# VectorE slot schedule: when the gate-times-softplus product of the first tile is issued

A Trainium2 kernel in raw Bass, reviewed for correctness before it was run.

## The reference

~~~python
import numpy as np
import jax
import jax.numpy as jnp
def _softmax(x, axis=-1):
    return jax.nn.softmax(x, axis=axis)
def _gelu(x):
    return jax.nn.gelu(x, approximate=True)
def _silu(x):
    return jax.nn.silu(x)
def _sigmoid(x):
    return jax.nn.sigmoid(x)
def _layernorm(x, axis=-1, eps=1e-05):
    m = jnp.mean(x, axis=axis, keepdims=True)
    v = jnp.var(x, axis=axis, keepdims=True)
    return (x - m) / jnp.sqrt(v + eps)
def _scatter_add(tgt, idx, src, axis=0):
    return tgt.at[idx].add(src)
def _segment_sum(src, seg, n):
    return jax.ops.segment_sum(src, seg, n)
kernel_name = 'mk_audio_tower_d1_tok_audfeat1024_r4_b6c59b'
def setup_inputs(seed: int=0):
    np.random.seed(seed)
    _w = jnp.asarray
    def _rec_inputs():
        import jax
        import jax.numpy as jnp
        _rk = jax.random.key(seed)
        x = 0.00021031 + 1.00007 * jax.random.normal(jax.random.fold_in(_rk, 1), (8, 750, 256), jnp.float32)
        return x
    x = _rec_inputs()
    def _L0_tok_setup():
        import jax, jax.numpy as jnp
        import numpy as np
        DIM = 256
        SEGMENT_SIZE = 256
        DILATION_RATE = 2
        key = jax.random.key(seed)
        x = jax.random.normal(key, (4, 2048, DIM), dtype=jnp.float32)
        return {'x': x}
    _L0_tok_all = _L0_tok_setup()
    _L0_tok_in = {k: v for k, v in _L0_tok_all.items() if k in ()}
    del _L0_tok_all
    def _L0_attn_setup():
        import jax, jax.numpy as jnp
        import numpy as np
        DIM = 256
        def _circ_conv(x, key):
            D = x.shape[-1]
            return jnp.fft.irfft(jnp.fft.rfft(x, axis=-1) * jnp.fft.rfft(key), n=D, axis=-1)
        def _circ_corr(x, key):
            D = x.shape[-1]
            return jnp.fft.irfft(jnp.fft.rfft(x, axis=-1) * jnp.conj(jnp.fft.rfft(key)), n=D, axis=-1)
        key = jax.random.key(seed)
        k0, k1, k2 = jax.random.split(key, 3)
        B, T, D = (4, 512, DIM)
        x = jax.random.normal(k0, (B, T, D), dtype=jnp.float32)
        bind_key = jax.random.normal(k1, (D,), dtype=jnp.float32) * 0.02
        unbind_key = jax.random.normal(k2, (D,), dtype=jnp.float32) * 0.02
        gate = jnp.ones((1,), dtype=jnp.float32)
        decay = jnp.asarray(0.9, dtype=jnp.float32)
        return {'x': x, 'bind_key': bind_key, 'unbind_key': unbind_key, 'gate': gate, 'decay': decay}
    _L0_attn_all = _L0_attn_setup()
    _L0_attn_in = {k: v for k, v in _L0_attn_all.items() if k in ('bind_key', 'unbind_key', 'gate', 'decay')}
    del _L0_attn_all
    def _L0_ffn_setup():
        import jax, jax.numpy as jnp
        import numpy as np
        B, N, D = (4, 1024, 256)
        E, K, H, ITERS = (8, 2, 64, 2)
        DT = 0.1
        C = 2 * D
        def _gelu(x):
            return jax.nn.gelu(x, approximate=False)
        def _inl(ctrl, xs, vs, mu):
            a, b, g = jnp.split(ctrl, 3, axis=-1)
            v_next = jax.nn.sigmoid(a) * vs - jax.nn.softplus(b) * (xs - mu)
            x_next = xs + DT * jax.nn.sigmoid(g) * v_next
            return (x_next, v_next)
        def _experts(ctx, idx, w1, b1, w2, b2):
            out = jnp.zeros((ctx.shape[0], w2.shape[2]), ctx.dtype)
            for e in range(E):
                h = _gelu(ctx @ w1[e] + b1[e])
                o = h @ w2[e] + b2[e]
                out = out + jnp.where((idx == e)[:, None], o, jnp.float32(0))
            return out
        def _forward(x, integration_weight, mu, router_w1, router_b1, router_w2, router_b2, halt_w1, halt_b1, halt_w2, halt_b2, expert_w1, expert_b1, expert_w2, expert_b2, shared_w1, shared_b1, shared_w2, shared_b2, shared_weight, refine_w1, refine_b1, refine_w2, refine_b2):
            b, n, d = x.shape
            xf = x.reshape(b * n, d)
            logits = _gelu(xf @ router_w1 + router_b1) @ router_w2 + router_b2
            probs = jax.nn.softmax(logits, axis=-1)
            topk_p, topk_i = jax.lax.top_k(probs, K)
            topk_p = topk_p / jnp.sum(topk_p, axis=-1, keepdims=True)
            flat_idx = topk_i.reshape(-1)
            flat_w = topk_p.reshape(-1, 1)
            v = jnp.zeros_like(xf)
            integrated = xf
            for _ in range(ITERS):
                ctx = jnp.concatenate([integrated, v], axis=-1)
                shared_ctrl = _gelu(ctx @ shared_w1 + shared_b1) @ shared_w2 + shared_b2
                x_sh, v_sh = _inl(shared_ctrl, integrated, v, mu)
                sw = jax.nn.sigmoid(shared_weight)
                ctx_e = jnp.repeat(ctx, K, axis=0)
                x_e = jnp.repeat(integrated, K, axis=0)
                v_e = jnp.repeat(v, K, axis=0)
                ctrl = _experts(ctx_e, flat_idx, expert_w1, expert_b1, expert_w2, expert_b2)
                x_r, v_r = _inl(ctrl, x_e, v_e, mu)
                x_r = (x_r * flat_w).reshape(-1, K, d).sum(axis=1)
                v_r = (v_r * flat_w).reshape(-1, K, d).sum(axis=1)
                x_next = sw * x_sh + (1.0 - sw) * x_r
                v_next = sw * v_sh + (1.0 - sw) * v_r
                halt = jax.nn.sigmoid(_gelu(integrated @ halt_w1 + halt_b1) @ halt_w2 + halt_b2)
                integrated = integrated + halt * (x_next - integrated)
                v = v + halt * (v_next - v)
            refined = _gelu(integrated @ refine_w1 + refine_b1) @ refine_w2 + refine_b2
            out = xf + integration_weight * refined
            return out.reshape(b, n, d)
        key = jax.random.key(seed)
        ks = jax.random.split(key, 12)
        rn = lambda k, s, sc=0.02: jax.random.normal(k, s, dtype=jnp.float32) * sc
        z = lambda s: jnp.zeros(s, jnp.float32)
        return {'x': jax.random.normal(ks[0], (B, N, D), dtype=jnp.float32), 'integration_weight': jnp.full((D,), 0.5, jnp.float32), 'mu': z((D,)), 'router_w1': rn(ks[1], (D, D // 4)), 'router_b1': z((D // 4,)), 'router_w2': rn(ks[2], (D // 4, E)), 'router_b2': z((E,)), 'halt_w1': rn(ks[3], (D, D // 4)), 'halt_b1': z((D // 4,)), 'halt_w2': rn(ks[4], (D // 4, 1)), 'halt_b2': z((1,)), 'expert_w1': rn(ks[5], (E, C, H)), 'expert_b1': z((E, H)), 'expert_w2': rn(ks[6], (E, H, 3 * D)), 'expert_b2': z((E, 3 * D)), 'shared_w1': rn(ks[7], (C, H)), 'shared_b1': z((H,)), 'shared_w2': rn(ks[8], (H, 3 * D)), 'shared_b2': z((3 * D,)), 'shared_weight': jnp.float32(0.5), 'refine_w1': rn(ks[9], (D, 2 * D)), 'refine_b1': z((2 * D,)), 'refine_w2': rn(ks[10], (2 * D, D)), 'refine_b2': z((D,))}
    _L0_ffn_all = _L0_ffn_setup()
    _L0_ffn_in = {k: v for k, v in _L0_ffn_all.items() if k in ('integration_weight', 'mu', 'router_w1', 'router_b1', 'router_w2', 'router_b2', 'halt_w1', 'halt_b1', 'halt_w2', 'halt_b2', 'expert_w1', 'expert_b1', 'expert_w2', 'expert_b2', 'shared_w1', 'shared_b1', 'shared_w2', 'shared_b2', 'shared_weight', 'refine_w1', 'refine_b1', 'refine_w2', 'refine_b2')}
    del _L0_ffn_all
    return {'x': x, 'L0_attn_bind_key': _L0_attn_in['bind_key'], 'L0_attn_unbind_key': _L0_attn_in['unbind_key'], 'L0_attn_gate': _L0_attn_in['gate'], 'L0_attn_decay': _L0_attn_in['decay'], 'L0_ffn_integration_weight': _L0_ffn_in['integration_weight'], 'L0_ffn_mu': _L0_ffn_in['mu'], 'L0_ffn_router_w1': _L0_ffn_in['router_w1'], 'L0_ffn_router_b1': _L0_ffn_in['router_b1'], 'L0_ffn_router_w2': _L0_ffn_in['router_w2'], 'L0_ffn_router_b2': _L0_ffn_in['router_b2'], 'L0_ffn_halt_w1': _L0_ffn_in['halt_w1'], 'L0_ffn_halt_b1': _L0_ffn_in['halt_b1'], 'L0_ffn_halt_w2': _L0_ffn_in['halt_w2'], 'L0_ffn_halt_b2': _L0_ffn_in['halt_b2'], 'L0_ffn_expert_w1': _L0_ffn_in['expert_w1'], 'L0_ffn_expert_b1': _L0_ffn_in['expert_b1'], 'L0_ffn_expert_w2': _L0_ffn_in['expert_w2'], 'L0_ffn_expert_b2': _L0_ffn_in['expert_b2'], 'L0_ffn_shared_w1': _L0_ffn_in['shared_w1'], 'L0_ffn_shared_b1': _L0_ffn_in['shared_b1'], 'L0_ffn_shared_w2': _L0_ffn_in['shared_w2'], 'L0_ffn_shared_b2': _L0_ffn_in['shared_b2'], 'L0_ffn_shared_weight': _L0_ffn_in['shared_weight'], 'L0_ffn_refine_w1': _L0_ffn_in['refine_w1'], 'L0_ffn_refine_b1': _L0_ffn_in['refine_b1'], 'L0_ffn_refine_w2': _L0_ffn_in['refine_w2'], 'L0_ffn_refine_b2': _L0_ffn_in['refine_b2']}
def reference(x, L0_attn_bind_key, L0_attn_unbind_key, L0_attn_gate, L0_attn_decay, L0_ffn_integration_weight, L0_ffn_mu, L0_ffn_router_w1, L0_ffn_router_b1, L0_ffn_router_w2, L0_ffn_router_b2, L0_ffn_halt_w1, L0_ffn_halt_b1, L0_ffn_halt_w2, L0_ffn_halt_b2, L0_ffn_expert_w1, L0_ffn_expert_b1, L0_ffn_expert_w2, L0_ffn_expert_b2, L0_ffn_shared_w1, L0_ffn_shared_b1, L0_ffn_shared_w2, L0_ffn_shared_b2, L0_ffn_shared_weight, L0_ffn_refine_w1, L0_ffn_refine_b1, L0_ffn_refine_w2, L0_ffn_refine_b2):
    import jax
    import jax.numpy as jnp
    def _L0_tok_ref(x):
        import jax, jax.numpy as jnp
        import numpy as np
        DIM = 256
        SEGMENT_SIZE = 256
        DILATION_RATE = 2
        B, S, D = x.shape
        pad = -S % SEGMENT_SIZE
        x = jnp.pad(x, ((0, 0), (0, pad), (0, 0)))
        x = x.reshape(B, -1, SEGMENT_SIZE, D)
        x = x[:, :, ::DILATION_RATE, :]
        q = k = v = x
        scale = 1.0 / jnp.sqrt(jnp.asarray(D, dtype=x.dtype))
        scores = jnp.einsum('bsqd,bskd->bsqk', q, k) * scale
        probs = jax.nn.softmax(scores, axis=-1)
        attn = jnp.einsum('bsqk,bskd->bsqd', probs, v)
        return attn.reshape(B, -1, D)
    def _L0_attn_ref(x, bind_key, unbind_key, gate, decay):
        import jax, jax.numpy as jnp
        import numpy as np
        DIM = 256
        def _circ_conv(x, key):
            D = x.shape[-1]
            return jnp.fft.irfft(jnp.fft.rfft(x, axis=-1) * jnp.fft.rfft(key), n=D, axis=-1)
        def _circ_corr(x, key):
            D = x.shape[-1]
            return jnp.fft.irfft(jnp.fft.rfft(x, axis=-1) * jnp.conj(jnp.fft.rfft(key)), n=D, axis=-1)
        B, T, D = x.shape
        bound = _circ_conv(x, bind_key)
        d = jax.nn.sigmoid(decay)
        pos = jnp.arange(T, dtype=x.dtype)
        diff = pos[:, None] - pos[None, :]
        causal = diff >= 0
        decay_matrix = jnp.where(causal, d ** jnp.maximum(diff, 0.0), 0.0)
        hologram = jnp.einsum('ts,bsd->btd', decay_matrix, bound)
        retrieved = _circ_corr(hologram, unbind_key)
        return x + gate * retrieved
    def _L0_ffn_ref(x, integration_weight, mu, router_w1, router_b1, router_w2, router_b2, halt_w1, halt_b1, halt_w2, halt_b2, expert_w1, expert_b1, expert_w2, expert_b2, shared_w1, shared_b1, shared_w2, shared_b2, shared_weight, refine_w1, refine_b1, refine_w2, refine_b2):
        import jax, jax.numpy as jnp
        import numpy as np
        B, N, D = (4, 1024, 256)
        E, K, H, ITERS = (8, 2, 64, 2)
        DT = 0.1
        C = 2 * D
        def _gelu(x):
            return jax.nn.gelu(x, approximate=False)
        def _inl(ctrl, xs, vs, mu):
            a, b, g = jnp.split(ctrl, 3, axis=-1)
            v_next = jax.nn.sigmoid(a) * vs - jax.nn.softplus(b) * (xs - mu)
            x_next = xs + DT * jax.nn.sigmoid(g) * v_next
            return (x_next, v_next)
        def _experts(ctx, idx, w1, b1, w2, b2):
            out = jnp.zeros((ctx.shape[0], w2.shape[2]), ctx.dtype)
            for e in range(E):
                h = _gelu(ctx @ w1[e] + b1[e])
                o = h @ w2[e] + b2[e]
                out = out + jnp.where((idx == e)[:, None], o, jnp.float32(0))
            return out
        def _forward(x, integration_weight, mu, router_w1, router_b1, router_w2, router_b2, halt_w1, halt_b1, halt_w2, halt_b2, expert_w1, expert_b1, expert_w2, expert_b2, shared_w1, shared_b1, shared_w2, shared_b2, shared_weight, refine_w1, refine_b1, refine_w2, refine_b2):
            b, n, d = x.shape
            xf = x.reshape(b * n, d)
            logits = _gelu(xf @ router_w1 + router_b1) @ router_w2 + router_b2
            probs = jax.nn.softmax(logits, axis=-1)
            topk_p, topk_i = jax.lax.top_k(probs, K)
            topk_p = topk_p / jnp.sum(topk_p, axis=-1, keepdims=True)
            flat_idx = topk_i.reshape(-1)
            flat_w = topk_p.reshape(-1, 1)
            v = jnp.zeros_like(xf)
            integrated = xf
            for _ in range(ITERS):
                ctx = jnp.concatenate([integrated, v], axis=-1)
                shared_ctrl = _gelu(ctx @ shared_w1 + shared_b1) @ shared_w2 + shared_b2
                x_sh, v_sh = _inl(shared_ctrl, integrated, v, mu)
                sw = jax.nn.sigmoid(shared_weight)
                ctx_e = jnp.repeat(ctx, K, axis=0)
                x_e = jnp.repeat(integrated, K, axis=0)
                v_e = jnp.repeat(v, K, axis=0)
                ctrl = _experts(ctx_e, flat_idx, expert_w1, expert_b1, expert_w2, expert_b2)
                x_r, v_r = _inl(ctrl, x_e, v_e, mu)
                x_r = (x_r * flat_w).reshape(-1, K, d).sum(axis=1)
                v_r = (v_r * flat_w).reshape(-1, K, d).sum(axis=1)
                x_next = sw * x_sh + (1.0 - sw) * x_r
                v_next = sw * v_sh + (1.0 - sw) * v_r
                halt = jax.nn.sigmoid(_gelu(integrated @ halt_w1 + halt_b1) @ halt_w2 + halt_b2)
                integrated = integrated + halt * (x_next - integrated)
                v = v + halt * (v_next - v)
            refined = _gelu(integrated @ refine_w1 + refine_b1) @ refine_w2 + refine_b2
            out = xf + integration_weight * refined
            return out.reshape(b, n, d)
        return _forward(x, integration_weight, mu, router_w1, router_b1, router_w2, router_b2, halt_w1, halt_b1, halt_w2, halt_b2, expert_w1, expert_b1, expert_w2, expert_b2, shared_w1, shared_b1, shared_w2, shared_b2, shared_weight, refine_w1, refine_b1, refine_w2, refine_b2)
    h = _L0_tok_ref(x)
    h = h + _L0_attn_ref(_layernorm(h, axis=-1), L0_attn_bind_key, L0_attn_unbind_key, L0_attn_gate, L0_attn_decay)
    h = h + _L0_ffn_ref(_layernorm(h, axis=-1), L0_ffn_integration_weight, L0_ffn_mu, L0_ffn_router_w1, L0_ffn_router_b1, L0_ffn_router_w2, L0_ffn_router_b2, L0_ffn_halt_w1, L0_ffn_halt_b1, L0_ffn_halt_w2, L0_ffn_halt_b2, L0_ffn_expert_w1, L0_ffn_expert_b1, L0_ffn_expert_w2, L0_ffn_expert_b2, L0_ffn_shared_w1, L0_ffn_shared_b1, L0_ffn_shared_w2, L0_ffn_shared_b2, L0_ffn_shared_weight, L0_ffn_refine_w1, L0_ffn_refine_b1, L0_ffn_refine_w2, L0_ffn_refine_b2)
    return h
_drawn_inputs = setup_inputs
def setup_inputs(seed=0):
    import zlib
    import numpy as np
    out = dict(_drawn_inputs(seed))
    spreads = {'L0_ffn_integration_weight': (0.5, 0.6),
     'L0_ffn_mu': (0.0, 0.8),
     'L0_ffn_router_b1': (0.0, 2.0),
     'L0_ffn_router_b2': (0.0, 2.0),
     'L0_ffn_halt_b1': (0.0, 2.0),
     'L0_ffn_expert_b1': (0.0, 2.0),
     'L0_ffn_expert_b2': (0.0, 2.0),
     'L0_ffn_shared_b1': (0.0, 2.0),
     'L0_ffn_shared_b2': (0.0, 2.0),
     'L0_ffn_refine_b1': (0.0, 0.8),
     'L0_ffn_refine_b2': (0.0, 0.465)}
    factors = {'L0_ffn_router_w1': 35.096,
     'L0_ffn_router_w2': 25.572,
     'L0_ffn_halt_w1': 8.0,
     'L0_ffn_halt_w2': 8.0,
     'L0_ffn_expert_w1': 29.189,
     'L0_ffn_expert_w2': 25.077,
     'L0_ffn_shared_w1': 8.0,
     'L0_ffn_shared_w2': 8.0,
     'L0_ffn_refine_w1': 4.414,
     'L0_ffn_refine_w2': 4.101}
    for name, (base, spread) in spreads.items():
        noise = np.random.default_rng([zlib.crc32(name.encode()), seed]).standard_normal(out[name].shape)
        drawn = base * np.exp(spread * noise) if base else spread * noise
        out[name] = jnp.asarray(drawn.astype(out[name].dtype))
    for name, factor in factors.items():
        out[name] = (out[name] * factor).astype(out[name].dtype)
    return out
~~~

## The kernel before

This version passed the check below.

Parts that the change does not touch are left out, as marked.

~~~python
import concourse.bass as bass
from concourse import mybir
from contextlib import ExitStack
P = 128
BATCH, SEQ, D = 8, 750, 256
SEG, DIL = 256, 2
NS = -(-SEQ // SEG)
NT = BATCH * NS
TAIL = (SEQ - (NS - 1) * SEG + DIL - 1) // DIL
E, HID, REF = 8, 64, 512
KD = D // P
EC = E * HID // P
PC = EC - 1
ORDER = [1, 2, 3, 4, 5, 6, 0, 7]
REP, NREP = 36, 4
MR = (NREP - 1) * REP + E
BR = 3
NX = 2 * NS
LATE = NT - 3
LN_EPS = 1e-5
_KEPT = [[("ident", P)],
         [("part", 3), ("decay", 1), ("gate", 1), ("sw", 1), ("b1r", 1),
# ... lines 23 to 26 left out
_STAGED = [[("bind", KD * D), ("unbind", KD * D)],
# ... lines 28 to 32 left out
_ALL = sum(_KEPT + _STAGED, [])
# ... lines 34 to 41 left out
OFF = _offsets()
NKEPT, NSTAGED = _columns(_KEPT), _columns(_STAGED)
TAN, RB = BR * BR * D, BR * D
NWORK = NS * (TAN + RB) + 3 * BR * D + 2 * D
# ... lines 46 to 64 left out
PARTS = [slice(0, 2), slice(2, EC)]
ENDS = [slice(0, HID), slice(HID, P)]
def audio_layer(nc, x, turned_x, params, out):
    fp32, f32r, bf16 = mybir.dt.float32, mybir.dt.float32r, mybir.dt.bfloat16
    u32 = mybir.dt.uint32
    ALU, ACT, AX = mybir.AluOpType, mybir.ActivationFunctionType, mybir.AxisListType
    ctx = ExitStack()
    with ctx:
        def sb(name, shape, dt=fp32):
            return ctx.enter_context(nc.sbuf_tensor(name, shape, dt))
        def ps(name, cols):
            return ctx.enter_context(nc.psum_tensor(name, [P, cols], fp32))
        def sem(name):
            return ctx.enter_context(nc.semaphore(name))
# ... lines 79 to 97 left out
        SK = HID + 2
# ... lines 99 to 273 left out
        def _(pool):
            TT = nc.gpsimd.tensor_tensor
# ... lines 276 to 688 left out
        def _(act):
            AF = nc.scalar.activation
# ... lines 691 to 907 left out
                    passed(act, dif_v, f)
                    AF(tw[:, :], dif[:, :], ACT.Tanh, scale=0.5).then_inc(tw_sb, 1)
                    if f.low < 2:
                        spread(f)
                if t.low == 0:
                    softplus_of(m, t)
                if z.exists():
                    softmaxed(z)
                    if z.low == 0:
                        rates()
                if n.exists():
                    unit(n, 1, u2_sb, u2_ps, ctl[0], 3)
                if t.newest():
                    shared_units(t, 0, s2_sb, sh2, sab2, halt2_ps, sl2_v, f.at(1))
                    passed(act, hm2_v, n, per=3)
                    passed(act, gl2_v, n)
                    expert_units(True, False, f.at(1))
                    hi_part(t, 0, f.at(1), gh2_sb, gl2_v)
                if f.exists() and f.low > 1:
                    spread(f)
                if f.low == 0:
                    first_weight()
                if t.newest() or m.exists() and not n.exists():
                    passed(act, rl1_ps, m, back=1)
                    state(x2T, pc, D, m, x2T_ps, x2T_sb)
                if n.exists():
                    unit(n, 2, u2_sb, u2_ps, ctl[1], 3)
                if t.low == 0:
                    act.wait_ge(set_dve, 5)
                    AF(r2[0][:, :, :].rearrange("p c m -> p (c m)"), staged("r2"), ACT.Copy).then_inc(set_act, 1)
            run(slot)
        @block.vector
        def _(dve):
            V = nc.vector
            links = [0]
            def link(ins):
                links[0] += 1
                ins.then_inc(dve_link, 1)
                dve.wait_ge(dve_link, links[0])
            for s in (NS - 1, 2 * NS - 1):
                last = V.memset(xa[s][96:P, :], 0.0)
            last.then_inc(pad_zero, 1)
            V.memset(half, 0.5)
            V.memset(mask[:, :, :], 0.0)
            V.memset(decays[:, :], 1.0)
            V.memset(ones[:, :], 1.0)
            for s in range(NS):
                link(V.memset(w3[s][:, :], 0.0))
            for s in (sab1, sab2):
                V.tensor_copy(s[HID:SK, 1, :], ones[HID:SK, :])
            def rates():
                dve.wait_ge(par_in[1], 16)
                dve.wait_ge(set_act, 1)
                link(V.tensor_scalar(dcol, dcol, 1.0, None, ALU.add))
                link(V.reciprocal(dcol, dcol))
                link(V.tensor_scalar(decays[:, :], decays[:, :], dcol, None, ALU.mult))
            def branch_rates():
                link(V.tensor_scalar(swc, swc, 1.0, None, ALU.add))
                link(V.reciprocal(swc, swc))
                link(V.tensor_scalar(omsw, swc, -1.0, 1.0, ALU.mult, ALU.add))
                V.tensor_scalar(homsw, omsw, 0.5, None, ALU.mult)
                link(V.tensor_scalar(nomsw, omsw, -0.5, None, ALU.mult))
                for s in range(NS):
                    link(V.tensor_copy(w3[s][:, 0:1], swc))
                link(V.tensor_scalar(hb2h, pv("hb2"), 0.5, None, ALU.mult))
            part = [par[:, OFF["part"][0] + i:OFF["part"][0] + i + 1] for i in range(3)]
            def gated_mix():
                dve.wait_ge(set_pe, 2)
                V.tensor_scalar(mix[:, :, :].rearrange("p k m -> p (k m)"), pa[:, :], pv("gate"), None,
                                ALU.mult).then_inc(set_dve, 1)
            def shared_weight_low(ks):
                dve.wait_ge(set_act, 2)
                w2bm = staged("w2b").rearrange("p (k m) -> p k m", k=3)
                for k in ks:
                    last = V.scalar_tensor_tensor(w2b[:, k, :], w2b[:, k, :].bitcast(fp32), part[k], w2bm[:, k, :],
                                                  ALU.mult, ALU.add)
                return last
            def first_weight_low():
                dve.wait_ge(set_act, 5)
                V.tensor_tensor(w1s_x[1][:, :, :, :], w1s[:, 0:KD, :, :], w1s_x[0][:, :, :, :].bitcast(fp32), ALU.subtract)
                V.tensor_tensor(w1e_x[1][:, :, :, :], w1e[:, 0:KD, :, :], w1e_x[0][:, :, :, :].bitcast(fp32),
                                ALU.subtract).then_inc(set_dve, 1)
            def refine_weight():
                dve.wait_ge(stage_in[4], 16)
                r2m = staged("r2").rearrange("p (c m) -> p c m", c=REF // P)
                V.tensor_tensor(r2m, r2m, pv("iw").unsqueeze(1).to_broadcast([P, REF // P, D]),
                                ALU.mult).then_inc(set_dve, 1)
            def routed_weight_low(k):
                dve.wait_ge(set_act, 3)
                last = V.tensor_tensor(w2e[1][:, k, :], staged("w2e").rearrange("p (k m) -> p k m", k=PC)[:, k, :],
                                       w2e[0][:, k, :].bitcast(fp32), ALU.subtract)
                if k == PC - 1:
                    last.then_inc(set_dve, 1)
            def shared_lo(tile, s_sb, sh, sab, done):
                passed(dve, s_sb, tile)
                V.tensor_tensor(sab[HID:P, 0, :], sh[0:HID, :], sab[0:HID, 0, :].bitcast(fp32), ALU.subtract).then_inc(done, 1)
            def mask_hi(tile, j, part, joint, done, read, back):
                passed(dve, read, tile, back=back, per=BR, step=j + 2)
                for i, c in enumerate(PARTS if j == 0 else [slice(0, EC)]):
                    passed(dve, me_sb, tile, per=2, step=i + j + 1)
                    passed(dve, e_sb, joint, per=2, step=i + j + 1)
                    V.tensor_tensor(hm[0][:, j, c, :], ge[:, c, part, :], pairs(tile, j, c), ALU.mult).then_inc(done, 1)
            def end_lo(tile, j, part, gl_v, hi_v, done):
                passed(dve, gl_v, tile)
                passed(dve, hi_v, tile, per=3, step=2 + j)
                r = ENDS[j]
                V.tensor_tensor(hm[0][ENDS[1 - j], j, PC, :], gl[r, PC, part, :], mexp[tile.s][r, 2 * PC + j, :],
                                ALU.mult).then_inc(done, 1)
            def part_lo(tile, part, gh_sb, gl_v, read):
                passed(dve, gh_sb, tile)
                passed(dve, read, tile, back=1, per=3)
                V.tensor_tensor(gl[:, :, part, :], ge[:, :, part, :], gh[:, :, part, :].bitcast(fp32),
                                ALU.subtract).then_inc(gl_v, 1)
            def first_halves(f):
                part_lo(f, 1, gh1_sb, gl1_v, hl1_g)
                passed(dve, tw_sb, f)
                V.tensor_scalar(w3[f.s][:, 1:2], tw[:, :], homsw, homsw, ALU.mult, ALU.add)
                V.tensor_scalar(w3[f.s][:, 2:3], tw[:, :], nomsw, homsw, ALU.mult, ALU.add).then_inc(w3_v, 1)
                passed(dve, w3_v, f)
            def last_refine_lo(o):
                passed(dve, rl2_ps, o, back=1)
                for i in range(2):
                    passed(dve, rgh_sb, o, step=1 + i)
                    c = slice(2 * i, 2 * i + 2)
                    V.tensor_tensor(rgp[1][:, c, :], rg[:, c, :], rgp[0][:, c, :].bitcast(fp32),
                                    ALU.subtract).then_inc(rgl_g, 1)
            def output(o):
                passed(dve, rl2_ps, o)
                passed(dve, base_g, o)
                if o.b > 0:
                    dve.wait_ge(y_out[o.s], 16 * o.b)
                V.tensor_tensor(y[o.s][:, :], refined(o), base[o.x][:, :], ALU.add).then_inc(y_v, 1)
            def gated(t):
                passed(dve, sp1_sb, t)
                V.scalar_tensor_tensor(pq[:, :, 1, :], tan[t.s][:, 1, :, :], 1.0, pq[:, :, 0, :], ALU.add,
                                       ALU.mult).then_inc(pq1_v, 1)
            def weighted(t):
                passed(dve, pq1_v, t)
                link(V.tensor_scalar(acc[:, :, :], pq[:, 0, :, :], w3[t.s][:, 0:1], None, ALU.mult))
                for j in range(1, BR):
                    link(V.scalar_tensor_tensor(acc[:, :, :], pq[:, j, :, :], w3[t.s][:, j:j + 1], acc[:, :, :],
                                                ALU.mult, ALU.add))
            def moved(t):
                passed(dve, th1_sb, t)
                link(V.tensor_scalar(nh[:, :], th1[:, t.s:t.s + 1], -0.5, -0.5, ALU.mult, ALU.add))
                passed(dve, u0_g, t)
                link(V.scalar_tensor_tensor(vu[t.s][:, :, :], acc[:, :, :], nh[:, :],
                                            u0[t.s][:, :].unsqueeze(1).to_broadcast([P, 2, D]), ALU.mult, ALU.mult))
                V.scalar_tensor_tensor(x1[t.s][:, :], vu[t.s][:, 1, :], 0.05, xf[t.s][:, :], ALU.mult,
                                       ALU.add).then_inc(x1_v, 1)
            def gates(m):
                if m.low == 0:
                    dve.wait_ge(set_pool, 3)
                passed(dve, u2_sb, m, per=BR)
                if m.low < NT - 2:
                    passed(dve, gate_sb, m)
                    return
                for j in range(BR):
                    last = V.tensor_scalar(gw[:, j, :], tan[m.s][:, 1, j, :], 1.0, w3[m.s][:, j:j + 1], ALU.add, ALU.mult)
                link(last)
            def velocity_gates(m):
                V.scalar_tensor_tensor(tan[m.s][:, 0, :, :], tan[m.s][:, 2, :, :], 1.0, gw[:, :, :], ALU.add, ALU.mult)
            def products(m):
                passed(dve, sp2_sb, m)
                V.tensor_tensor(tan[m.s][:, 1, :, :], rb[m.s][:, :, :], gw[:, :, :], ALU.mult).then_inc(prod_v, 1)
                passed(dve, prod_v, m)
            def summed(m):
                link(V.tensor_tensor(both[:, :, :], tan[m.s][:, 0:2, 0, :], tan[m.s][:, 0:2, 1, :], ALU.add))
                V.tensor_tensor(both[:, :, :], both[:, :, :], tan[m.s][:, 0:2, 2, :], ALU.add).then_inc(sums_v, 1)
            def second_moved(m):
                passed(dve, u1_g, m)
                passed(dve, sums_v, m)
                link(V.tensor_tensor(both[:, :, :], both[:, :, :], vu[m.s][:, :, :], ALU.mult))
                passed(dve, th2_sb, m)
                V.tensor_scalar(h2c[:, :], th2[:, m.s:m.s + 1], 0.025, 0.025, ALU.mult, ALU.add)
                link(V.scalar_tensor_tensor(t1[:, :], both[:, 0, :], 0.5, both[:, 1, :], ALU.mult, ALU.subtract))
                passed(dve, x2T_ps, m, back=1)
                V.scalar_tensor_tensor(x2[:, :], t1[:, :], h2c[:, :], x1[m.s][:, :], ALU.mult,
                                       ALU.add).then_inc(x2_v, 1)
            def slot(t):
                z, e, f, n, m, o = t.at(3), t.at(2), t.at(1), t.at(-1), t.at(-2), t.at(-3)
                last_in = n.exists() and not t.exists()
                if f.exists():
                    passed(dve, xnT_ps, f)
                    for q in range(KD):
                        carry = 0.0 if f.s == 0 else holo[f.s - 1][:, q, P - 1:P]
                        if f.s and q == 0:
                            passed(dve, scan_v, f, back=1)
                        last = V.tensor_tensor_scan(holo[f.s][:, q, :], decays[:, :], pc[:, q * P:(q + 1) * P], carry,
                                                    ALU.mult, ALU.add)
                    last.then_inc(scan_v, 1)
                    if f.low == 0:
                        gated_mix()
                if t.low == 0:
                    shared_weight_low(range(2, 3)).then_inc(set_dve, 1)
                if t.exists():
                    last_ps, back = (u2_ps, 2) if m.exists() else (u1_ps, 1)
                    mask_hi(t, 1, 1, t, hm1_v, last_ps, back)
                    for j in range(2):
                        end_lo(t, j, 1, gl1_v, hm1_v, en1_v)
                if f.exists():
                    passed(dve, retr_ps, f)
                    passed(dve, hx_g, f)
                    passed(dve, base_g, f, back=1)
                    link(V.tensor_tensor(h2[:, :], pd[:, 0:D], hx[:, :], ALU.add))
                    link(V.bn_stats(st[:, :], h2[:, :]))
                    passed(dve, rs2_g, f, back=1)
                    V.bn_aggr(mv2[:, :], st[:, :]).then_inc(mv2_v, 1)
                if n.exists() and t.exists() and n.low > 0:
                    weighted(n)
                if f.exists():
                    passed(dve, rs2_g, f)
                    passed(dve, mv2_v, f)
                    V.tensor_scalar(xf[f.s][:, :], h2[:, :], mv2[:, 0:1], rs2[:, :], ALU.subtract,
                                    ALU.mult).then_inc(xf_v, 1)
                    if f.low == 0:
                        branch_rates()
                        shared_weight_low(range(1))
                    if f.low == 1:
                        first_weight_low()
                if n.exists() and t.exists():
                    if n.low == 0:
                        gated(n)
                        weighted(n)
                    moved(n)
                if m.exists() and not last_in:
                    gates(m)
                    velocity_gates(m)
                if f.exists():
                    passed(dve, lg_ps, f)
                    link(V.tensor_tensor(lg[:, :], pd[:, 0:E], pv("b2r"), ALU.add))
                    link(V.max(top[:, :], lg[:, :]))
                    second = top[:, 1:2]
                    V.tensor_scalar(over[:, :], lg[:, :], second, None, ALU.is_gt)
                    V.tensor_scalar(tied[:, :], lg[:, :], second, None, ALU.is_equal)
                    link(V.tensor_scalar(need[:, :], top[:, 0:1], second, 1.0, ALU.is_equal, ALU.add))
                    link(V.tensor_tensor_scan(count[:, :], ones[:, 0:E], tied[:, :], 0.0, ALU.mult, ALU.add))
                    link(V.scalar_tensor_tensor(chosen[:, :], count[:, :], need[:, :], tied[:, :], ALU.is_le, ALU.mult))
                    link(V.tensor_tensor(chosen[:, :], chosen[:, :], over[:, :], ALU.add))
                    link(V.tensor_tensor_scan(place[:, :], ones[:, 0:E], chosen[:, :], 0.0, ALU.mult, ALU.add))
                    passed(dve, mT_ps, f, back=1)
                    copies = [P, NREP, E]
                    for j in range(2):
                        last = V.scalar_tensor_tensor(
                            mask[:, j, :].rearrange("p (r m) -> p r m", r=NREP)[:, :, 0:E],
                            place[:, :].unsqueeze(1).to_broadcast(copies), float(j + 1),
                            chosen[:, :].unsqueeze(1).to_broadcast(copies), ALU.is_equal, ALU.mult)
                    last.then_inc(mask_v, 1)
                    link(V.scalar_tensor_tensor(side[:, :], place[:, :], 1.5, chosen[:, :], ALU.subtract, ALU.mult))
                    passed(dve, tw_sb, f, back=1)
                    V.scalar_tensor_tensor(side[:, :], lg[:, :], -2.0, side[:, :], ALU.mult, ALU.mult,
                                           accum_out=dif[:, :]).then_inc(dif_v, 1)
                    if f.low == 0:
                        shared_weight_low(range(1, 2))
                if o.exists() and t.exists():
                    output(o)
                if m.exists() and not last_in and not t.newest():
                    products(m)
                    summed(m)
                if t.newest():
                    gated(t)
                    weighted(t)
                if n.exists() and t.exists():
                    shared_lo(n, s2_sb, sh2, sab2, sl2_v)
                    mask_hi(n, 0, 0, f, hm2_v, u1_ps, -1)
                if t.newest():
                    moved(t)
                if z.exists():
                    passed(dve, score_ps, z)
                    passed(dve, ex_sb, z, back=1)
                    V.tensor_scalar(sc[:, :], pd[:, 0:P], -float(D) ** -0.5, None, ALU.mult, ALU.min,
                                    accum_out=nmx[:, z.s:z.s + 1]).then_inc(smax_v, 1)
                    if z.low == 1:
                        rates()
                if e.exists():
                    passed(dve, ex_sb, e)
                    passed(dve, h_sb, e, back=1)
                    V.reciprocal(rinv[:, :], esum[:, e.s:e.s + 1]).then_inc(rinv_v, 1)
                if n.exists():
                    last_ps, back = (u1_ps, -1) if t.exists() else (u2_ps, 1)
                    joint = n.at(2)
                    if not t.exists():
                        mask_hi(n, 0, 0, joint, hm2_v, last_ps, back)
                    mask_hi(n, 1, 0, joint, hm2_v, last_ps, back)
                    part_lo(n, 0, gh2_sb, gl2_v, hl2_g)
                    for j in range(2):
                        end_lo(n, j, 0, gl2_v, hm2_v, en2_v)
                if t.exists() and not t.newest() and t.low > 0:
                    gated(t)
                if f.exists():
                    shared_lo(f, s1_sb, sh1, sab1, sl1_v)
                    if f.low == 0:
                        routed_weight_low(0)
                        routed_weight_low(1)
                    if f.low == 1:
                        refine_weight()
                    if f.low > 1:
                        first_halves(f)
                if e.exists():
                    passed(dve, h_sb, e)
                    link(V.bn_stats(st[:, :], h[:, :]))
                    passed(dve, rs1_g, e, back=1)
                    V.bn_aggr(mv1[:, :], st[:, :]).then_inc(mv1_v, 1)
                if f.low == 0:
                    routed_weight_low(2)
                if m.exists() and f.exists():
                    second_moved(m)
                if e.exists():
                    passed(dve, rs1_g, e)
                    passed(dve, mv1_v, e)
                    passed(dve, xnT_ps, e, back=1)
                    V.tensor_scalar(xn[:, :], h[:, :], mv1[:, 0:1], rs1[:, :], ALU.subtract,
                                    ALU.mult).then_inc(xn_v, 1)
                if f.exists():
                    last_ps, back = (u2_ps, 2) if n.exists() else (u1_ps, 1)
                    mask_hi(f, 0, 1, f, hm1_v, last_ps, back)
                    if f.low < 2:
                        first_halves(f)
                if m.exists():
                    if last_in:
                        gates(m)
                        velocity_gates(m)
                    if last_in or t.newest():
                        products(m)
                        summed(m)
                    if m.exists() and not f.exists():
                        second_moved(m)
                if t.newest():
                    shared_lo(t, s2_sb, sh2, sab2, sl2_v)
                if o.newest():
                    last_refine_lo(o)
                if o.exists() and not t.exists():
                    output(o)
            run(slot)
def _pack(i):
    import numpy as np
    a = {n: np.zeros((P, w), np.float32) for n, w in _ALL}
    a["ident"][:] = np.eye(P)
    for k, e in enumerate(ORDER):
        a["expand"][e, k * HID:(k + 1) * HID] = 1
    raised = np.zeros((P, 3), np.float32)
    raised[HID, 0] = 1
    raised[2 * REP:2 * REP + E, 1] = 1
    raised[0:E, 2] = 1
    a["part"][:] = raised - 1
    turn = (-(np.arange(D)[:, None] + np.arange(D)[None, :])) % D
    for name, key in (("bind", "L0_attn_bind_key"), ("unbind", "L0_attn_unbind_key")):
        a[name][:] = i[key][turn].reshape(KD, P, D).transpose(1, 0, 2).reshape(P, KD * D)
    a["decay"][:] = i["L0_attn_decay"]
    a["gate"][:] = i["L0_attn_gate"]
    f = {k[len("L0_ffn_"):]: v for k, v in i.items() if k.startswith("L0_ffn_")}
    a["sw"][:] = f["shared_weight"]
    chunks = lambda w: w.reshape(-1, P, w.shape[1]).transpose(1, 0, 2)
    a["w1r"][:] = chunks(f["router_w1"]).reshape(P, -1)
    a["b1r"][0:HID, 0] = f["router_b1"]
    a["w2r"][0:HID] = f["router_w2"]
    a["b2r"][:] = f["router_b2"]
    a["mu"][:] = f["mu"]
    a["iw"][:] = f["integration_weight"]
    a["rb2"][:] = f["refine_b2"]
    w1 = f["expert_w1"][ORDER].transpose(1, 0, 2).reshape(2 * D, E * HID)
    a["w1e"][:] = chunks(w1).reshape(P, -1)
    s = a["w1s"].reshape(P, 2 * KD, P)
    s[:, :, 0:HID] = chunks(f["shared_w1"])
    s[:, 0:KD, HID:P] = chunks(f["halt_w1"])
    order = np.r_[D:3 * D, 0:D]
    w2, b2 = f["expert_w2"][:, :, order], f["expert_b2"][:, order]
    a["w2e"][:] = chunks(w2[ORDER[0:2 * PC]].reshape(2 * PC * HID, 3 * D)).reshape(P, -1)
    twice = lambda w: np.tile(w, (P // HID, 1))
    a["w2a"][:] = np.concatenate([twice(w) for w in (f["shared_w2"][:, order], w2[ORDER[-2]], w2[ORDER[-1]])], axis=1)
    w2b = a["w2b"].reshape(P, 3, 3 * D)
    w2b[0:HID, 0] = f["shared_w2"][:, order]
    w2b[HID:HID + 2, 0] = f["shared_b2"][order]
    w2b[0:HID, 1] = w2[ORDER[-2]]
    w2b[HID:P, 2] = w2[ORDER[-1]]
    for r in range(2):
        w2b[(2 + r) * REP:(2 + r) * REP + E, 1] = b2
        w2b[r * REP:r * REP + E, 2] = b2
    a["w2h"][HID:P] = f["halt_w2"]
    a["r1"][:] = chunks(f["refine_w1"]).reshape(P, -1)
    a["r2"][:] = chunks(f["refine_w2"]).reshape(P, -1)
    a["b1e"][:] = f["expert_b1"][ORDER].reshape(EC, P).T
    a["b1s"][:, 0] = np.r_[f["shared_b1"], f["halt_b1"]]
    a["rb1"][:] = f["refine_b1"].reshape(REF // P, P).T
    a["hb2"][:] = f["halt_b2"]
    return np.concatenate([a[n] for n, _ in _ALL], axis=1)
def _turned(x):
    import numpy as np
    rows = np.zeros((BATCH, NS * P, D), np.float32)
    rows[:, 0:SEQ // DIL] = x[:, ::DIL]
    tiles = rows.reshape(NT, P, KD, P).transpose(0, 3, 2, 1)
    return np.ascontiguousarray(tiles).reshape(NT * P, KD * P)
def kernel(**inputs):
    import numpy as _np
    import concourse.bacc as _bacc
    from concourse import mybir as _mybir
    from concourse.bass_utils import run_bass_kernel_spmd as _run
    i = {k: _np.asarray(v) for k, v in inputs.items()}
    arrays = {"x_dram": _np.ascontiguousarray(i["x"].reshape(BATCH * SEQ, D)), "turned_dram": _turned(i["x"]),
              "params_dram": _pack(i)}
    nc = _bacc.Bacc("TRN2", target_bir_lowering=False, num_devices=1, dynamic_dma_scratch_size=2048)
    args = [nc.dram_tensor(n, a.shape, _mybir.dt.from_np(a.dtype), kind="ExternalInput").ap()
            for n, a in arrays.items()]
    out = nc.dram_tensor("out_dram", (NT * P, D), _mybir.dt.float32, kind="ExternalOutput").ap()
    audio_layer(nc, *args, out)
    r = _run(nc, [arrays], core_ids=[0])
    return r.results[0]["out_dram"].reshape(BATCH, NS * P, D)
~~~

## The change

The first tile's first-iteration product, (tanh + 1) times softplus into `pq[:, :, 1, :]`, ran in the following slot only after the second layer norm of the tile ahead. The change issues it sooner, right after the expert masks and before VectorE waits for the retrieval matmul, so the product fills time otherwise spent waiting. The weighted sum and the state update of that tile stay where they were. All other tiles keep their schedule.

~~~diff
--- before.py
+++ after.py
@@ -1104,8 +1104,10 @@
                     last_ps, back = (u2_ps, 2) if m.exists() else (u1_ps, 1)
                     mask_hi(t, 1, 1, t, hm1_v, last_ps, back)
                     for j in range(2):
                         end_lo(t, j, 1, gl1_v, hm1_v, en1_v)
+                if n.low == 0 and t.exists():
+                    gated(n)
                 if f.exists():
                     passed(dve, retr_ps, f)
                     passed(dve, hx_g, f)
                     passed(dve, base_g, f, back=1)
@@ -1126,9 +1128,8 @@
                     if f.low == 1:
                         first_weight_low()
                 if n.exists() and t.exists():
                     if n.low == 0:
-                        gated(n)
                         weighted(n)
                     moved(n)
                 if m.exists() and not last_in:
                     gates(m)
~~~

## The check

The check is the build for the chip, then a run in the instruction-level simulator with its race detector on. The run must end, and the outputs must be finite and agree with the reference within bounds. The ways it can end:

A. it passes
B. a data race: two accesses to the same memory (SBUF, PSUM or DRAM) that nothing orders, a PSUM bank conflict among them
C. a semaphore race: a wait that different increments can meet, or an increment or clear that is not ordered with a wait and can change what the wait sees
D. deadlock or hang: instructions wait on each other for ever, whether the build finds the cycle, the simulator stops, or the run times out
E. NaN or inf turns up in an output or on the way
F. wrong values: finite, but they differ from the reference by more than the check allows
G. a read of memory that was never written or still holds another tile's data, or an access out of bounds
H. the build refuses the kernel: no space, an operand or instruction that the hardware rules do not allow, or a check of the builder such as low-precision accumulation
I. the chip stops the program with an error

## The review, before the run

**What moves.** Only `gated(n)` for `n.low == 0` moves. Reading `low` as the tile number, this is the slot with t = 1, n = 0, f = 2. It passes `h2`, `bn_stats`, `bn_aggr`, and `xf` of tile 2. The guard `n.low == 0 and t.exists()` selects the same slot as the removed nested test, so the call still runs exactly once.

**Deadlock.** `gated(0)` waits on `sp1_sb` of tile 0.
- ScalarE issues that work in slot 0: `if t.low == 0: softplus_of(m, t)`, after `passed(act, dif_v, f)`, the Tanh and `spread(f)` for f = 1.
- VectorE produces `dif_v` of tile 1 in its own slot 0.
- At the new place VectorE has already run `mask_hi(t, 1, 1, ...)` for tile 1. That needs `me_sb`, apparently the result of `spread(1)`, and `e_sb`, from `expert_units`; both precede the softplus on ScalarE.
- What is crossed is `mv2_v` and `xf_v` of tile 2. Slot-0 softplus of tile 0 has no visible need of either.
- ScalarE's later `act.wait_ge(set_dve, 5)` comes after the softplus. Its five increments all come from VectorE slots before t = 1: `gated_mix`, `routed_weight_low(2)`, `shared_weight_low(range(2, 3))`, `first_weight_low`, `refine_weight`.

No cycle found.

**Semaphore counts.** `pq1_v` rises once per `gated`. Tile 0 still precedes tile 1, whose call is near the end of slot 1 under `t.low > 0`. `weighted(0)` still does `passed(dve, pq1_v, t)` later in the same stream. `gated` contains no `link`, so `dve_link` keeps its numbering.

**Inputs of the moved instruction.** It reads `tan[0][:, 1]` and `pq[:, :, 0, :]`.
- Both are covered by `sp1_sb`, given that ScalarE's first-iteration units of tile 0 precede the softplus. In slot 0 the visible units after it need `n.exists()`, which is false.
- Steady-state tiles use the same single wait, in the slot they belong to. The old waits on `retr_ps`, `hx_g` and `rs2_g` are not producers of these operands.

**Reuse after the product.** ScalarE may overwrite `tan[0]` for the second iteration, and `pq[:, :, 0, :]` for tile 1. The moved read finishes earlier than before. `weighted(0)` and `moved(0)` stay put, so a wait that protected the later reads still does. A wait on `pq1_v` alone would not cover `weighted`'s read of `pq[:, j, :, :]`. Steady state would have exposed that already, since there `gated(n)` runs a slot before `weighted(n)`.

**First write of `pq[:, :, 1, :]`.** This place deserves the least trust. `NWORK` and `staged(...)` suggest that work buffers lie over staged weights, and the layout is not shown. If `pq` shared bytes with `r2`, the old waits on GpSimd (`hx_g`, `rs2_g`) might have ordered its low-part read before this write, and the new place would lose that.
- `pq` interleaves its halves every 256 columns. ScalarE writes the even pieces in slot 0, before its own copy of `staged("r2")`. A 1024-column `r2` could therefore overlap at most the last 256 columns of `pq`.
- The explicit `dve.wait_ge(set_pool, 3)` in `gates` at m = 0 suggests that the overlap is with buffers first used in slot 2, such as `gw`.
- The `w2b` and `w2e` low parts are done on VectorE itself in earlier slots.

**Same-engine hazards.** `h2`, `st`, `mv2` and `xf` share no name with `pq` or `tan`. The result is consumed only after `pq1_v`. The Trainium skill's VectorE page says that program order alone does not make a same-engine read after write safe. Here that wait is kept.

**Operands, PSUM, numerics.** The instruction is unchanged and its operands are SBUF. The product has the same inputs, so values are identical. No PSUM bank is touched at the new place.

Chances: A 87, B 6, C 1, D 3, E 0.5, F 1, G 1, H 0.5, I 0.

Forecast: A.

## The result

The version passed the check.

## An earlier try

An earlier version of this change deadlocked:

~~~text
DeadlockException: Deadlock detected!
simulate(): machine quiescent with 11 timeline(s) still parked — deadlock:
  core 0 I-10082: parked on SemWait { wait: SyncWait { sync_type: semaphore, id: 191, ant_name: Some("pq1_v"), wait_mode: sem_ge_imm, wait_value: Some(1), wait_reg: None }, receive_overhead_ns: 7 }
  core 0 I-10084: parked on DeviceAcquire { device: Engine { engine: DVE, component: WAIT_STAGE }, role: OTHER, parts: DeviceParts { mask: 65535, mode: 0 } }
  core 0 I-10086: parked on DeviceAcquire { device: Engine { engine: DVE, component: WAIT_STAGE }, role: OTHER, parts: DeviceParts { mask: 65535, mode: 0 } }
  core 0 I-10088: parked on DeviceAcquire { device: Engine { engine: DVE, component: WAIT_STAGE }, role: OTHER, parts: DeviceParts { mask: 65535, mode: 0 } }
  core 0 I-1593: parked on SemWait { wait: SyncWait { sync_type: semaphore, id: 185, ant_name: Some("x1_v"), wait_mode: sem_ge_imm, wait_value: Some(1), wait_reg: None }, receive_overhead_ns: 12 }
  core 0 I-281: parked on SemWait { wait: SyncWait { sync_type: semaphore, id: 162, ant_name: Some("x1h_sb"), wait_mode: sem_ge_imm, wait_value: Some(1), wait_reg: None }, receive_overhead_ns: 8 }
[cut]
~~~

From that version to this one:

~~~diff
--- before.py
+++ after.py
@@ -1099,18 +1099,20 @@
                     if f.low == 0:
                         gated_mix()
                 if t.low == 0:
                     shared_weight_low(range(2, 3)).then_inc(set_dve, 1)
                 if t.exists():
                     last_ps, back = (u2_ps, 2) if m.exists() else (u1_ps, 1)
                     mask_hi(t, 1, 1, t, hm1_v, last_ps, back)
                     for j in range(2):
                         end_lo(t, j, 1, gl1_v, hm1_v, en1_v)
+                if n.low == 0 and t.exists():
+                    gated(n)
                 if f.exists():
                     passed(dve, retr_ps, f)
                     passed(dve, hx_g, f)
                     passed(dve, base_g, f, back=1)
                     link(V.tensor_tensor(h2[:, :], pd[:, 0:D], hx[:, :], ALU.add))
                     link(V.bn_stats(st[:, :], h2[:, :]))
                     passed(dve, rs2_g, f, back=1)
                     V.bn_aggr(mv2[:, :], st[:, :]).then_inc(mv2_v, 1)
                 if n.exists() and t.exists() and n.low > 0:
~~~

## Which parts matter

Each of these was run through the same check:

- the change without its part at lines 1108 to 1108 (from `if f.exists():`) of the kernel before: deadlocked ("DeadlockException: Deadlock detected! / simulate(): machine quiescent with 11 timeline(s) still parked — deadlock: /   core 0 I-10082: parked on SemWait { wait: SyncWait { sync_type: semaphore, id: 191, ant_name: Some("pq1_v"), wait_mode: sem_ge_imm, wait_value: Some(1), wait_reg: None }, receive_overhead_ns: 7 }")
- the change without its part at lines 1130 to 1130 (from `gated(n)`) of the kernel before: failed with a data race ("RaceCondition: Single-core race (core 0) / READ(work) without proper synchronization with prior op WRITE(work) which is DVE instruction #113, but this READ is only synchronized with DVE instructions through #111. / Prior Instruction I-10084 : DVE TensorScalarPtr wait:S[sp1_sb]>=1 out=[dt.float32@work_set+10240:[[12032, 128], [512, 3], [1, 256]]] in=[dt.float32@work_set+768:[[12032, 128], [1, 768]], 1, dt.float32@work_set+9984:[[12032, 128], [512, 3], [1, 256]]] op0=AluOpType.add reverse0=False op1=AluOpType.mult reverse1=False apply_transpose=False is_te")

## Why

**The move has two halves, and each was run alone.** The change inserts `gated(n)` after the `end_lo` loop and deletes the call just before `weighted(n)`. The full change passes. Each half alone fails, in a different way.

**Only the deletion: no product for tile 0.** This is the run without the insertion. Its listing matches the earlier try's as far as both are printed.
- `weighted(n)` begins with `passed(dve, pq1_v, t)`, and the listing shows I-10082 parked on `pq1_v` with `wait_value: Some(1)`.
- Further on in the same slot comes `gated(t)`, under `if t.exists() and not t.newest() and t.low > 0:`. It would increment `pq1_v`, but it stands after the waiter on the same engine. The call under `t.newest()` is also after the waiter.
- VectorE thus waits for an instruction behind its own wait. The three DVE entries parked on `WAIT_STAGE` fit a queue held up there.
- The parked wait on `x1_v` fits as well: `moved(n)` makes that increment and stands after `weighted(n)`.

**Only the insertion: two products for tile 0.** The race report names as the earlier write a DVE instruction with `wait:S[sp1_sb]>=1`, writing `work_set+10240` in three runs of 256 columns at a pitch of 512. That is the `pq[:, :, 1, :]` of `gated`.
- `pq1_v` reaches 1 at the first call, so the wait in `weighted` can pass while the second call is still writing.
- The count fits. If tile 2 is the `f` of that slot, the instructions are `gated`, the `h2` add, `bn_stats`, `bn_aggr`, the `xf` `tensor_scalar` and the second `gated`. With the last as #113, `bn_aggr` is #111, and `passed(dve, mv2_v, f)` orders just that far. This assumes that waits are not numbered.
- The extra increment would also put later `pq1_v` waits one ahead of their tiles. The run stopped at the race, so that consequence was not run.

**Why one call at the new place holds.**
- Inputs: `passed(dve, sp1_sb, t)` moves with the call. ScalarE issues the softplus under `if t.low == 0: softplus_of(m, t)`, a slot before the VectorE wait in code order. The passing run shows that the wait can be met there.
- Output: `weighted(n)` keeps its wait on `pq1_v`. With one increment for tile 0, a value of 1 means that its product is complete.
- Numbering: `gated` calls no `link`, so the counts on `dve_link` stay as they were.
- Crossed work: the instruction passes `h2`, `st`, `mv2` and `xf`, none of which it reads or writes.
- Trip: `n.low == 0 and t.exists()` selects the slot of the nested test that guarded the deleted call. The wait value of 1 on `sp1_sb` fits the first tile.

**The shared work area.** The race text places `pq` at columns 9984 to 11519 of a 12032-column row, which equals `NWORK`. The full change passed with the race detector on. No unordered access to those columns was therefore found, whatever staged weights may have lain there.

**What is not settled.** The bodies of `passed`, `run`, `softplus_of` and `staged` are in lines left out, so the reading of `low` as a tile number is inferred. No run shows how much earlier the call could go. Whether the move saves time is not shown.

## On a chip

No run on a chip is shown, so the gain in time is open. The Trainium skill's SBUF page says that a VectorE instruction with two SBUF inputs, as this one has, contends with GpSimd instructions that read SBUF, so the new place may meet other GpSimd work; by that page the cost is blocking time. The order of product and weighted sum rests on the code's `pq1_v` wait.

## The review in hindsight

The forecast was right. The step that the partial runs bear out was counting the calls: "The guard `n.low == 0 and t.exists()` selects the same slot as the removed nested test, so the call still runs exactly once." The two partial runs show that a count other than one fails. Zero calls deadlock on `pq1_v`, and two calls race on `pq`.

The second useful step was "`weighted(0)` still does `passed(dve, pq1_v, t)` later in the same stream", which names the wait that both failures involve.

The place given least trust, a possible overlap of `pq` with staged weights, brought no report from the race detector. The layout is in lines left out, so the doubt was fair and was given a small chance.

## What to carry to other kernels

When a call that increments a semaphore moves within one engine's stream, check that exactly one copy runs ahead of the wait it feeds. With none, the engine can wait on an increment that stands later in its own queue. With two, the first increment can satisfy the wait while the second write is still in flight, so check that the count a wait asks for cannot be reached before the last write that the wait has to cover is complete.
